# A change to a kernel

A Trainium2 kernel in raw Bass. Each change is traced through the code before it is run; then its result is given, and at the end why.

## The inputs

From the reference program:

~~~python
kernel_name = 'mk_gnn_preln_d1_gnn_r64_127d04'
~~~

The reference program's inputs, by name, type and shape:

~~~text
x: float32 [100000, 128]
src: int32 [25000]
dst: int32 [25000]
edge_weight: float32 [25000]
L0_gnn_W1: float32 [128, 256]
L0_gnn_b1: float32 [256]
L0_gnn_Wrel2: float32 [256, 256]
L0_gnn_brel2: float32 [256]
L0_gnn_Wroot2: float32 [256, 256]
L0_gnn_Wrel3: float32 [256, 128]
L0_gnn_brel3: float32 [128]
L0_gnn_Wroot3: float32 [256, 128]
L0_gnn_g0: float32 [128]
L0_gnn_be0: float32 [128]
L0_gnn_g1: float32 [256]
L0_gnn_be1: float32 [256]
L0_gnn_g2: float32 [256]
L0_gnn_be2: float32 [256]
L0_gnn_g3: float32 [128]
L0_gnn_be3: float32 [128]
~~~

## The kernel

This version passes the check below. Parts that the changes do not touch are left out, as marked.

~~~python
from contextlib import ExitStack
import concourse.bass as bass
from concourse import mybir
FP = mybir.dt.float32
FR = mybir.dt.float32r
BF = mybir.dt.bfloat16
I32 = mybir.dt.int32
ALU = mybir.AluOpType
ACT = mybir.ActivationFunctionType
AXIS = mybir.AxisListType
P = 125
C = 128
G = 8
W = P * G
EG = 4
CW = P * EG
CH = W // CW
NS = 4
ES = 2
QS = 4
QG = EG // 2
ROWS_A = 112
# ... lines 23 to 25 left out
class Phase:
# ... lines 27 to 30 left out
    def sb(self, name, shape, dt=FP):
        return self.memory.enter_context(self.nc.sbuf_tensor(f"{self.name}_{name}", shape, dt))
    def pb(self, name, banks):
        return self.memory.enter_context(self.nc.psum_tensor(f"{self.name}_{name}", [128, banks, 512], FP))
    def sem(self, name):
        s = self.memory.enter_context(self.nc.semaphore(f"{self.name}_{name}"))
        self.sems.append(s)
        return s
    def slots(self, name, n):
        return [self.sem(f"{name}{j}") for j in range(n)]
# ... lines 41 to 43 left out
    def __exit__(self, kind, *rest):
        if kind is None:
            self.ctx.__exit__(None, None, None)
            if self.sems:
                with self.nc.Block() as block:
                    @block.gpsimd
                    def _(pool):
# ... lines 51 to 53 left out
        return False
def wait_use(eng, sem, i, per=1, upto=None, base=0):
# ... lines 56 to 62 stand in the diff
    most = max(slots for slots, _ in streams)
    extra = max(-(-lag // slots) for slots, stages in streams for lag, _ in stages)
    def round_(i):
        for turn in range(most):
            for slots, stages in streams:
                if (turn + 1) * slots % most:
                    continue
                j = (turn + 1) * slots // most - 1
                for lag, step in stages:
# ... lines 72 to 78 stand in the diff
        with eng.Fori(peeled, rounds) as i:
# ... lines 80 to 91 stand in the diff
    @block.sync
    def _(sp):
        run(sp, "sync")
    @block.gpsimd
    def _(pool):
        run(pool, "gpsimd")
    @block.scalar
    def _(act):
        run(act, "scalar")
    @block.tensor
    def _(pe):
        run(pe, "tensor")
    @block.vector
    def _(dve):
        run(dve, "vector")
def before(i, j, d, slots):
    return i - (d - j + slots - 1) // slots if d > j else i, (j - d) % slots
def build(nc, x, src, dst, ew, prm, out):
    N, E = x.shape[0], src.shape[0]
    NT = N // W
    EC = E // CW
    ET = E // P
    TB = -(-ET // 128)
    TR = ET // TB
    tile_rows = lambda row: row.rearrange("(b t p) -> t b p", b=TB, p=P)
    DI, EI = NT // NS, EC // ES
# ... lines 118 to 120 left out
    BN = NT * CH + EC
    def dram(name, shape, dt=FP):
        return nc.dram_tensor(name, shape, dt, kind="Internal").ap()
# ... lines 124 to 134 stand in the diff
    r_isrc = dram("row_inv_deg_src", (E,))
    r_rdst = dram("row_rsqrt_deg_dst", (E,))
    r_neg_edge = dram("row_neg_edge", (E,), BF)
# ... lines 138 to 141 left out
    with keep:
        def sb(name, shape, dt=FP):
            return keep.enter_context(nc.sbuf_tensor(name, shape, dt))
        ident = sb("ident", [128, 128])
# ... lines 146 to 152 left out
        bias = [None] + [sb(f"bias{n}", [C, k]) for n, k in ((1, 2), (2, 2), (3, 1))]
# ... lines 154 to 156 left out
        sca = [sb(f"bn_scale{n}", [C, k]) for n, k in enumerate((1, 2, 2, 1))]
        sft = [sb(f"bn_shift{n}", [C, k]) for n, k in enumerate((1, 2, 2, 1))]
# ... lines 159 to 167 stand in the diff
        front = keep.enter_context(ExitStack())
        def front_sb(name, shape, dt=FP):
            return front.enter_context(nc.sbuf_tensor(name, shape, dt))
# ... lines 171 to 176 left out
        dst_c = front_sb("dst_cols", [P, ET], I32)
        msrc = front_sb("map_src", [P, ET, 2])
        gathered = {key: [keep.enter_context(nc.semaphore(f"sw_{key}{j}")) for j in range(QS)]
                    for key in ("ln", "map_out", "map_in", "src", "out")}
        stood = {"ln": 0, "src": 0}
        with Phase(nc, "setup") as ph:
# ... lines 183 to 189 stand in the diff
            pos_i = ph.sb("pos_i", [P, ET], I32)
            same = ph.sb("same", [P, ET])
# ... lines 192 to 198 left out
            last_sum = ph.sb("last_sum", [P, 1])
            pos_n = ph.sb("pos_n", [P, ET])
# ... lines 201 to 207 stand in the diff
            pst2 = ph.pb("ps2", 1)
            pst3 = ph.pb("ps3", 1)
            pst4 = ph.pb("ps4", 3)
            rows_i, rows_f = ph.sb("rows_i", [TR, 3, TB, P], I32), ph.sb("rows_f", [TR, 3, TB, P])
            rows_in, rows_ready, turned = ph.sem("rows_in"), ph.sem("rows_ready"), ph.sem("turned")
            counted = ph.sem("counted")
            block = ph.start()
            @block.sync
            def _(sp):
# ... lines 217 to 222 left out
                sp.dma_start(dn_b[0:P - 1, :], dst[1:E - ET + 1].rearrange("(p t) -> p t", t=ET)).then_inc(edge_in, 16)
                sp.dma_start(dn_b[P - 1:P, 0:ET - 1], dst[E - ET + 1:E].rearrange("(a t) -> a t", a=1)).then_inc(edge_in, 16)
                sp.dma_start(rows_i[:, 0, :, :], tile_rows(src)).then_inc(rows_in, 16)
                sp.dma_start(rows_i[:, 1, :, :], tile_rows(dst)).then_inc(rows_in, 16)
                sp.dma_start(w1[:, 0, :], prm["W1"]).then_inc(wl, 16)
                for t, name in ((wroot[2], "Wroot2"), (wroot[3], "Wroot3"), (wrel[2], "Wrel2"), (wrel[3], "Wrel3")):
                    sp.dma_start(t[:, :, :], prm[name].rearrange("(k p) n -> p k n", p=C)).then_inc(wl, 16)
                vectors = [(bias[1], "b1"), (bias[2], "brel2"), (bias[3], "brel3")]
# ... lines 231 to 238 stand in the diff
                sp.dma_start(flat(r_same), same_row[:, :]).then_inc(ob, 16)
                sp.dma_start(flat(r_rdst), root[:, :]).then_inc(ob, 16)
# ... lines 241 to 243 left out
                sp.dma_start(node_map[0:N, :].rearrange("(p n) c -> p n c", p=P), blank[:, :, :]).then_inc(ob, 16)
# ... lines 245 to 266 left out
            def _(pe):
                pe.wait_ge(cst, 10)
                pe.wait_ge(ds, 4)
                pe.matmul(pst[0:1, 0, 0:P], pa[:, ET - 1:ET], ident[0:P, 0:P], start=True, stop=True).then_inc(ps_, 1)
                pe.matmul(pst2[0:1, 0, 0:P], sc[:, ET - 1:ET], ident[0:P, 0:P], start=True, stop=True).then_inc(ps_, 1)
# ... lines 272 to 278 stand in the diff
                        ins = pe.transpose(pst4[0:P, n, b * TR:(b + 1) * TR], rows_f[:, n, b, :], ident[0:TR, 0:TR])
                    ins.then_inc(turned, 1)
            @block.vector
            def _(dve):
                done = [0]
                def link(ins):
                    done[0] += 1
                    ins.then_inc(ds, 1)
                    dve.wait_ge(ds, done[0])
# ... lines 288 to 316 left out
                link(dve.tensor_tensor(dif[:, :], dif[:, :], last[:, :], ALU.mult))
                link(dve.tensor_tensor(sidx[:, :], dif[:, :], pos_n[:, :], ALU.add))
                link(dve.tensor_scalar(neg[:, :], last[:, :], -MASK, MASK, ALU.mult, ALU.add))
# ... lines 320 to 331 stand in the diff
                    if n == 2:
                        dve.wait_ge(ob, 16 * 8)
                        dve.tensor_copy(rows_f[:, 2, :, :], rows_i[:, 2, :, :]).then_inc(rows_ready, 1)
                    dve.wait_ge(turned, n + 1)
                    dve.tensor_copy(t[:, :], pst4[0:P, n, 0:ET])
        assert DI == EI
# ... lines 338 to 344 stand in the diff
            bw = gb * P
            base = 0 if dense else stood["ln"]
            got = ph.slots(f"{name}_rows", slots) if dense else gathered["ln"]
# ... lines 348 to 354 stand in the diff
            sm, df, q, ve, nm, rs, nb = (ph.sb(f"{name}_{n}", [P, slots, groups])
                                         for n in ("sum", "dif", "q", "ve", "nmean", "rstd", "nbias"))
            xn = ph.sb(f"{name}_xn", [P, slots, groups, C])
            ho = ph.sb(f"{name}_ho", [C, slots, groups * P])
            ps, bank0, ring = banks_at
            l_mom, l_nrm, l_turn, l_relu = (0, 2, 3, 4) if dense else (2, 3, 4, 5)
            parts = 32 if dense else 16 * groups
            rounds = DI if dense else EI
# ... lines 363 to 366 left out
            def sync(sp):
# ... lines 368 to 372 left out
                def store(i, j):
# ... lines 374 to 377 left out
                    wait_use(sp, rl[j], i, banks)
                    sp.dma_start(to.rearrange("c a w -> c (a w)"), ho[:, j, :]).then_inc(sto[j], 16)
                def end():
                    for j in range(slots):
                        sp.wait_ge(sto[j], 16 * rounds)
                return slots, ([(0, load)] if dense else []) + [(l_relu + 3, store)], end
# ... lines 384 to 391 stand in the diff
                        pool.indirect_dma_start(xt[:, j, g, :], None, x[:, :],
                                                bass.IndirectOffsetOnAxis(ap=cols[:, j, g:g + 1], axis=0)).then_inc(got[j], 16)
                def scale(i, j):
                    wait_use(pool, var[j], i)
                    pool.tensor_tensor(rs[:, j, :], ve[:, j, :], mhalf[0:P, 0:groups], ALU.pow).then_inc(rsq[j], 1)
                return slots, [] if dense else [(0, gather), (l_mom, scale)], None
            def vector(dve):
# ... lines 399 to 461 left out
                def column_stats(i, j):
                    for b in range(banks):
                        wait_use(dve, rl[j], i, banks, b + 1)
                        dve.sem_inc(gate, 1)
                        dve.bn_stats(stats[:, 0, (i * slots + j) * banks + b, :], ho[:, j, b * CW:(b + 1) * CW]).then_inc(st[j], 1)
                return slots, ([(0, first_moments), (2, scales)] if dense else
# ... lines 468 to 480 stand in the diff
                    for g in range(groups):
                        ins = act.activation(xn[:, j, g, :], xt[:, j, g, :], ACT.Identity,
                                             bias=nb[:, j, g:g + 1], scale=rs[:, j, g:g + 1])
                    ins.then_inc(hn[j], 1)
                def relu(i, j):
                    wait_use(act, sto[j], i - 1, 16)
                    if with_stats:
                        wait_use(act, st[j], i - 1, banks)
# ... lines 489 to 497 stand in the diff
                    i2, j2 = before(i, j, ring, slots)
                    wait_use(pe, rl[j2], i2, banks)
                    for b in range(banks):
                        for g in range(gb):
                            ins = pe.transpose(ps[:, bank(j, b), g * P:(g + 1) * P], xn[:, j, b * gb + g, :], ident[0:P, 0:P])
                        ins.then_inc(tr[j], 1)
# ... lines 504 to 515 left out
                def end():
                    for j in range(QS):
                        pool.wait_ge(sem[j], 16 * QG * EI)
# ... lines 519 to 551 left out
        def dense_layer(ph, n, kb, mb, h_in, h_out, ps):
# ... lines 553 to 556 left out
            st, sto, gate = ph.slots("dn_stat", NS), ph.slots("dn_stored", NS), ph.sem("dn_gate")
            spl = ph.slots("dn_split", NS)
            split = n == 2
            ahead = late + split
            hi = ph.sb("dn_hi", [C, NS, kb, W])
            if split:
                top, rest = (ph.sb(f"dn_{x}", [C, 2, kb, W], FR) for x in ("top", "rest"))
            ho = ph.sb("dn_ho", [C, NS, mb, W])
# ... lines 565 to 570 stand in the diff
                    k = i * NS + j
                    sp.dma_start(hi[:, j, :, :], h_in[k]).then_inc(got[j], 16)
                    if masked:
                        sp.dma_start(mk[:, j, :], masks_dense[k]).then_inc(got[j], 16)
# ... lines 575 to 584 stand in the diff
                    if split:
                        wait_use(pe, spl[j], i, 2 * kb * CH)
                    for u in range(per):
                        m, c = divmod(u, CH)
                        if u >= 2:
                            wait_use(pe, rl[j], i, per, u - 1)
                        else:
                            i1, j1 = before(i, j, 1, NS)
# ... lines 593 to 600 left out
                            terms = [(a[:, k, mc], b[:, k, cc]) for k in range(kb) for a, b in
                                     ((w_top, top[:, j % 2]), (w_top, rest[:, j % 2]), (w_rest, top[:, j % 2]))]
# ... lines 603 to 619 stand in the diff
                        m, c = divmod(u, CH)
                        wait_use(dve, rl[j], i, per, u + 1)
                        dve.sem_inc(gate, 1)
                        dve.bn_stats(stats[:, m, (i * NS + j) * CH + c, :], ho[:, j, m, c * CW:(c + 1) * CW]).then_inc(st[j], 1)
                return NS, [(ahead + 1, statistics)], None
            def vector_split(dve):
                def parts(i, j):
# ... lines 627 to 639 left out
        def edge_layer(ph, n, ps, slots):
# ... lines 641 to 672 left out
            if n == 2:
                inv = ph.sb("ed_inv", [C, slots, CW])
                ag = ph.sb("ed_rel", [C, slots, 2, CW])
            if n < 3:
                tb = ph.sb("ed_rows", [P, slots, EG, kb * C])
# ... lines 678 to 683 stand in the diff
            h_src = (hsi, in_a, 16 + 16 * (n == 2)) if n == 1 else (ho_s, rl_s, 2)
            def line(row, k):
                return by_chunk(row)[k].broadcast_to([C, CW])
            def sync(sp):
                def load_source(i, j):
                    k = i * slots + j
                    wait_use(sp, aff[j] if n == 1 else mm_s[j], i - 1, kb if n == 1 else 2)
# ... lines 691 to 693 left out
                def load_rows(i, j):
                    k = i * slots + j
                    if n == 1:
                        wait_use(sp, dz[j], i - 1, 4)
                    else:
                        wait_use(sp, scn[j], i - 1, kb)
                    sp.sem_inc(gate_l, 1)
                    sp.dma_start(ss[:, j, :], line(r_same, k)).then_inc(in_b[j], 16)
                    sp.dma_start(cf[:, j, :], line(r_coef, k)).then_inc(in_b[j], 16)
                    if n == 1:
                        sp.dma_start(rd[:, j, :], line(r_rdst, k)).then_inc(in_b[j], 16)
# ... lines 705 to 723 left out
            def tensor(pe):
                def turn(i, j):
                    wait_use(pe, gat[j], i, 16 * EG, base=base)
                    i1, j1 = before(i, j, 1, slots)
                    wait_use(pe, zz[j1], i1, 2)
                    for g in range(EG):
                        ins = pe.transpose(ps[:, BG, g * P:(g + 1) * P], tg[:, j, g, :], ident[0:P, 0:P])
                    ins.then_inc(tu[j], 1)
# ... lines 732 to 781 left out
                def table(half):
                    def turn_rows(i, j):
                        if half == 0:
                            i1, j1 = before(i, j, 1, slots)
                            wait_use(pe, ev_t[j1], i1, halves)
                            if n == 1:
                                wait_use(pe, dz[j], i, 4, 1)
                            else:
                                wait_use(pe, ev_r[j], i, 2)
                        else:
                            wait_use(pe, ev_t[j], i, halves, half)
                        for g in range(hg):
                            for k in range(kb):
                                e = (half * hg + g) * P
# ... lines 796 to 802 stand in the diff
                stages += [(l_src, source)] if n > 1 else []
                stages += [(l_rel, rel)] if n == 2 else []
                return slots, stages, None
            def vector(dve):
# ... lines 807 to 848 left out
                stages = [(l_dst, statistics)]
# ... lines 850 to 852 left out
            def scalar(act):
                def store_source(i, j):
                    wait_use(act, rl_s[j], i, 2)
                    act.dma_start(hs[1][i * slots + j], ho_s[:, j, :, :]).then_inc(sto_s[j], 16)
# ... lines 857 to 869 stand in the diff
                            act.wait_ge(sto_s[j], 16 * rounds)
                def source_affine(i, j):
                    wait_use(act, in_a[j], i, 32)
                    act.activation(hsi[:, j, 0, :], hsi[:, j, 0, :], ACT.Identity, bias=sft[0][:, 0:1], scale=sca[0][:, 0:1]).then_inc(za[j], 1)
                def source_relu(i, j):
                    wait_use(act, aff[j], i - 1, kb)
# ... lines 876 to 881 left out
                def affine(i, j):
                    src_t, src_sem, src_n = h_src
                    wait_use(act, scn[j], i - 1, kb)
                    for k in range(kb):
                        wait_use(act, src_sem[j], i, src_n, src_n if n == 1 else k + 1)
                        act.activation(xa[:, j, k, :], src_t[:, j, k, :], ACT.Identity, bias=sft[n - 1][:, k:k + 1],
                                       scale=sca[n - 1][:, k:k + 1]).then_inc(aff[j], 1)
                    if n == 1:
                        wait_use(act, in_c[j], i, n_c)
                        act.activation(hd_in[:, j, 0, :], hd_in[:, j, 0, :], ACT.Identity, bias=sft[0][:, 0:1],
                                       scale=sca[0][:, 0:1]).then_inc(da[j], 1)
                def rel_out(i, j):
                    wait_use(act, tr[j], i - 1, halves)
                    for m in range(2):
                        wait_use(act, mm_r[j], i, 2, m + 1)
                        act.activation(ag[:, j, m, :], ps[:, BD + m, 0:CW], ACT.Copy).then_inc(ev_r[j], 1)
                def table_out(half):
                    def rows_out(i, j):
                        if half == 0:
                            wait_use(act, sto_t[j], i - 1, 32)
                        wait_use(act, tr[j], i, halves, half + 1)
                        act.activation(tb[:, j, half * hg:(half + 1) * hg, :],
# ... lines 904 to 916 stand in the diff
                stages += [(l_src, source_relu)] if n > 1 else []
                stages += [(l_src if n > 1 else l_sum, affine)]
                stages += [(l_rel, rel_out)] if n == 2 else []
                stages += [(l_src + 1, store_source)] if n == 2 else []
# ... lines 921 to 927 stand in the diff
            steps_to_var = 10 if n >= 2 else 7
            with Phase(nc, f"fold{n}") as ph:
                s, pwd, pd = ph.sem("steps"), ph.sem("pow"), ph.sem("bias")
                mv = ph.sb("mv", [C, blocks, 2])
                t1, t2, t3 = (ph.sb(f"t{k}", [C, blocks]) for k in (1, 2, 3))
                ps = ph.pb("ps", 2)
# ... lines 934 to 957 left out
                    def link(ins):
                        done[0] += 1
                        ins.then_inc(s, 1)
                        dve.wait_ge(s, done[0])
# ... lines 962 to 1031 left out
        def source_rows():
            with Phase(nc, "sources") as ph:
                rows, pos_io, steps = ph.sem("rows"), ph.sem("positions_io"), ph.sem("steps")
# ... lines 1035 to 1063 left out
                def _(pe):
                    pe.wait_ge(steps, 4)
# ... lines 1066 to 1149 stand in the diff
            side_by_side(ph, DI, [layer_norm(ph, "ln_src", QS, QG, src_c, hs[0], (ps, 4, 2), False), map_scatter(ph),
                                  layer_norm(ph, "ln_dense", NS, G, None, h0, (ps, 0, 2), True)])
# ... lines 1152 to 1158 stand in the diff
            side_by_side(ph, EC // E1S, [edge_layer(ph, 1, ph.pb("ps", 8), E1S)])
        fold(1, 2, BN, wroot[2], wfold[2], bias[2], bfold[2])
        front.close()
        with Phase(nc, "l2") as ph:
            ps = ph.pb("ps", 8)
            splitting, dense = dense_layer(ph, 2, 2, 2, h1, h2, ps)
            side_by_side(ph, DI, [splitting, edge_layer(ph, 2, ps, ES), dense])
        fold(2, 2, BN, wroot[3], wfold[3], bias[3], bfold[3])
        with Phase(nc, "l3") as ph:
            ps = ph.pb("ps", 8)
# ... lines 1169 to 1178 stand in the diff
    from concourse.bass_utils import run_bass_kernel_spmd as run
    nc = bacc.Bacc("TRN2", target_bir_lowering=False, num_devices=1)
# ... lines 1181 to 1191 left out
~~~

## The check

Each version is built for the chip and then run in the instruction-level simulator with its race detector on. The run must end, and the outputs must be finite and agree with the reference within bounds. A version can fail by a data race, a semaphore race, a deadlock, NaN or inf, wrong values, a read of memory that it has not written, or a refusal by the build. The simulator fills memory that was never written with NaN and refuses most reads of bytes that still belong to an earlier tile. The race detector takes semaphore waits and drains, with what follows from them, as order. Queue order serves between TensorE's matmuls and transposes, except in the row-tile case below; on another engine it does not order a compute instruction's write after an earlier compute instruction's read, whatever the distance. It also counts as data races, when nothing orders them, two engines on one PSUM bank and 32-partition quadrant, reads included; two matmuls from different row tiles of one tiling mode into one bank and quadrant; and two Pool instructions in which different Q7 cores both read or both write the same 16 partitions, the cores being counted from each operand's start partition. A wait on an engine's compute instruction covers its earlier compute instructions. Most reads of SBUF or PSUM bytes last written under another tensor's name are refused, padding included.

## Change 1, to the kernel above

~~~diff
--- before.py
+++ after.py
@@ -56,7 +56,7 @@
     if isinstance(i, int) and i < 0:
         return
     eng.wait_ge(sem, i * per + (base + (per if upto is None else upto)))
-def pipeline(eng, rounds, streams):
+def pipeline(eng, rounds, streams, unrolled=False):
     streams = [x for x in streams if x[1]]
     if not streams:
         return
@@ -72,7 +72,7 @@
                     at, slot = before(i, j, lag, slots)
                     if not isinstance(at, int) or 0 <= at < rounds:
                         step(at, slot)
-    peeled = min(extra + 1, rounds)
+    peeled = rounds if unrolled else min(extra + 1, rounds)
     for i in range(peeled):
         round_(i)
     if peeled < rounds:
@@ -80,12 +80,12 @@
             round_(i)
     for i in range(rounds, rounds + extra):
         round_(i)
-def side_by_side(ph, rounds, works):
+def side_by_side(ph, rounds, works, unrolled=()):
     block = ph.start()
     def run(eng, name):
         parts = [w[name](eng) for w in works if name in w]
         if parts:
-            pipeline(eng, rounds, [(slots, stages) for slots, stages, _ in parts])
+            pipeline(eng, rounds, [(slots, stages) for slots, stages, _ in parts], name in unrolled)
             for _, _, end in parts:
                 if end:
                     end()
@@ -124,11 +124,12 @@
     h0 = dram("h0_dense", (NT, C, 1, W))
     h1 = dram("h1_dense", (NT, C, 2, W))
     h2 = dram("h2_dense", (NT, C, 2, W))
-    h3 = dram("h3_dense", (NT, C, 1, W))
+    h3 = dram("h3_rows", (N + E, C))
+    h3_tiles = h3[0:N, :].rearrange("(t p g) c -> t p g c", p=P, g=G)
+    h3_dst = dram("h3_dst_rows", (EC, P, EG, C))
     hs = [dram(f"h{n}_src", (EC, C, k, CW)) for n, k in ((0, 1), (1, 2), (2, 2))]
-    hd = [dram(f"h{n}_dst", (EC, C, k, CW)) for n, k in ((0, 1), (1, 2), (2, 2), (3, 1))]
+    hd = [dram(f"h{n}_dst", (EC, C, k, CW)) for n, k in ((0, 1), (1, 2), (2, 2))]
     tab = [None] + [dram(f"agg_rows{n}", (E + P, k * C)) for n, k in ((1, 1), (2, 2))]
-    x_dst = dram("x_dst", (E // P // QG, P, QG, C))
     node_map = dram("node_map", (N + E, 2))
     r_same = dram("row_same", (E,), BF)
     r_msg = dram("row_msg", (E,))
@@ -159,9 +160,9 @@
         stats = sb("bn_stats_all", [C, 2, BN, 6])
         pos_c = sb("pos_cols", [P, ET], I32)
         out_c = sb("out_cols", [P, ET], I32)
-        rounds_first = sb("rounds_first", [1, EI], I32)
+        chunks_of = sb("chunks_of_round", [1, DI], I32)
         mhalf = sb("minus_half", [128, G])
-        ones = sb("ones", [P, 128])
+        ones = sb("ones", [128, 128])
         zeros_c = sb("zeros_c", [128, 1])
         neg_share = sb("neg_share_of_dst", [128, 1])
         quiet = [None, None, sb("quiet2", [C, 2]), sb("quiet3", [C, 1])]
@@ -183,7 +184,7 @@
             wl, cst = ph.sem("weights_in"), ph.sem("constants")
             edge_in, fill = ph.sem("edges_in"), ph.sem("filled")
             ds, ps_, ob = ph.sem("dve_steps"), ph.sem("pe_steps"), ph.sem("rows_out")
-            last_in = ph.sem("last_nodes_in")
+            first_in, compared = ph.sem("first_nodes_in"), ph.sem("compared")
             d_b = ph.sb("dst_b", [P, ET], I32)
             dp_b = ph.sb("dst_prev", [P, ET], I32)
             dn_b = ph.sb("dst_next", [P, ET], I32)
@@ -201,7 +202,8 @@
             dif = ph.sb("dif", [P, ET])
             neg = ph.sb("neg_edge", [P, ET], BF)
             deg, root, halves = (ph.sb(n, [P, ET]) for n in ("degree", "rsqrt_degree", "halves"))
-            last_node, last_f, count = ph.sb("last_node", [1, EI], I32), ph.sb("last_node_f", [1, EI]), ph.sb("rounds", [1, EI])
+            first_node, first_f = ph.sb("first_node", [1, EC], I32), ph.sb("first_node_f", [1, EC])
+            below, count = ph.sb("below", [1, DI, EC]), ph.sb("count", [1, DI])
             same_row = ph.sb("same_row", [P, ET], BF)
             blank = ph.sb("map_blank", [P, N // P, 2])
             pst = ph.pb("ps", 1)
@@ -231,8 +233,8 @@
                 vectors += [(gam[n], f"g{n}") for n in range(4)] + [(bet[n], f"be{n}") for n in range(4)]
                 for t, name in vectors:
                     sp.dma_start(t[:, :], prm[name].rearrange("(k p) -> p k", p=C), allow_slow_non_contiguous=True).then_inc(wl, 16)
-                sp.dma_start(last_node[:, :], dst.rearrange("(o g e) -> o g e", o=1, g=EI)[:, :, E // EI - 1],
-                             allow_slow_non_contiguous=True).then_inc(last_in, 16)
+                sp.dma_start(first_node[:, :], dst.rearrange("(o k e) -> o k e", o=1, k=EC)[:, :, 0],
+                             allow_slow_non_contiguous=True).then_inc(first_in, 16)
                 sp.wait_ge(wl, 16 * (5 + len(vectors)))
                 sp.wait_ge(ds, 29)
                 flat = lambda r: r.rearrange("(p t) -> p t", t=ET)
@@ -272,7 +274,7 @@
                 pe.wait_ge(ds, 7)
                 pe.matmul(pst3[0:P, 0, 0:1], crow[0:1, 0:P], ident[0:1, 0:1], start=True, stop=True).then_inc(ps_, 1)
                 pe.wait_ge(counted, 1)
-                pe.matmul(pst[0:128, 0, 0:1], ones[:, :], last_sum[:, :], start=True, stop=True).then_inc(ps_, 1)
+                pe.matmul(pst[0:128, 0, 0:1], ones[0:P, :], last_sum[:, :], start=True, stop=True).then_inc(ps_, 1)
                 for n, ready in ((0, 1), (1, 1), (2, 2)):
                     pe.wait_ge(rows_ready, ready)
                     for b in range(TB):
@@ -320,12 +322,13 @@
                 dve.tensor_reduce(last_sum[:, :], last[:, :], AXIS.X, ALU.add).then_inc(counted, 1)
                 dve.wait_ge(ps_, 4)
                 dve.tensor_scalar(neg_share[:, :], pst[0:128, 0, 0:1], -1.0 / N, None, ALU.mult).then_inc(counted, 1)
-                dve.wait_ge(last_in, 16)
-                link(dve.tensor_copy(last_f[:, :], last_node[:, :]))
-                link(dve.tensor_scalar(count[:, :], last_f[:, :], 0.0, None, ALU.mult))
-                for n in range(1, DI):
-                    link(dve.scalar_tensor_tensor(count[:, :], last_f[:, :], float(n * NS * W), count[:, :], ALU.is_ge, ALU.add))
-                link(dve.tensor_copy(rounds_first[:, :], count[:, :]))
+                dve.wait_ge(first_in, 16)
+                link(dve.tensor_copy(first_f[:, :], first_node[:, :]))
+                for r in range(DI):
+                    dve.tensor_scalar(below[:, r, :], first_f[:, :], float((r + 1) * NS * W), None, ALU.is_lt).then_inc(compared, 1)
+                dve.wait_ge(compared, DI)
+                link(dve.tensor_reduce(count[:, :], below[:, :, :], AXIS.X, ALU.add))
+                link(dve.tensor_scalar(chunks_of[:, :], count[:, :], 1.0, None, ALU.max))
                 dve.wait_ge(rows_in, 32)
                 dve.tensor_copy(rows_f[:, 0:2, :, :], rows_i[:, 0:2, :, :]).then_inc(rows_ready, 1)
                 for n, t in enumerate((src_c, dst_c, out_c)):
@@ -338,7 +341,7 @@
         x_tiles = x.rearrange("(t p g) c -> t p g c", p=P, g=G)
         masks_dense = r_neg_node.rearrange("(t g) p -> t (g p)", g=G).rearrange("(t o) w -> t o w", o=1)
         by_chunk = lambda row: row.rearrange("(k o w) -> k o w", o=1, w=CW)
-        def layer_norm(ph, name, slots, groups, idx, dest, banks_at, with_stats, keep_rows=None):
+        def layer_norm(ph, name, slots, groups, idx, dest, banks_at, with_stats):
             dense = idx is None
             banks = max(groups * P // CW, 1)
             gb = groups // banks
@@ -348,7 +351,7 @@
             copied, gate = ph.slots(f"{name}_copied", slots), ph.sem(f"{name}_gate")
             mom, var, nrm, hn = (ph.slots(f"{name}_{n}", slots) for n in ("moments", "variance", "scales", "normalised"))
             tr, rl, sto, step = (ph.slots(f"{name}_{n}", slots) for n in ("transposed", "relu", "stored", "step"))
-            st, rsq, kept = (ph.slots(f"{name}_{n}", slots) for n in ("stat", "rsqrt", "kept"))
+            st, rsq = (ph.slots(f"{name}_{n}", slots) for n in ("stat", "rsqrt"))
             xt = ph.sb(f"{name}_x", [P, slots, groups, C])
             cols = ph.sb(f"{name}_idx", [P, slots, groups], I32)
             bs = ph.sb(f"{name}_bs", [P, slots, groups, 6])
@@ -384,8 +387,6 @@
             def gpsimd(pool):
                 def gather(i, j):
                     wait_use(pool, hn[j], i - 1)
-                    if keep_rows is not None:
-                        wait_use(pool, kept[j], i - 1, 32)
                     wait_use(pool, copied[j], i)
                     pool.sem_inc(gate, 1)
                     for g in range(groups):
@@ -468,13 +469,6 @@
                                [(0, indices), (l_nrm, shift), (l_mom, moments), (l_mom, variance)]) + (
                     [(5, column_stats)] if with_stats else []), None
             def scalar(act):
-                def keep_as_is(i, j):
-                    wait_use(act, got[j], i, parts, base=base)
-                    act.dma_start(keep_rows[i * slots + j][0:ROWS_A], xt[0:ROWS_A, j, :, :]).then_inc(kept[j], 16)
-                    act.dma_start(keep_rows[i * slots + j][ROWS_A:P], xt[ROWS_A:P, j, :, :]).then_inc(kept[j], 16)
-                def end():
-                    for j in range(slots):
-                        act.wait_ge(kept[j], 32 * rounds)
                 def normalise(i, j):
                     wait_use(act, nrm[j - j % 2 if dense else j], i)
                     wait_use(act, tr[j], i - 1, banks)
@@ -489,9 +483,7 @@
                     for b in range(banks):
                         wait_use(act, tr[j], i, banks, b + 1)
                         act.activation(ho[:, j, b * bw:(b + 1) * bw], ps[:, bank(j, b), 0:bw], ACT.Relu).then_inc(rl[j], 1)
-                if keep_rows is None:
-                    return slots, [(l_nrm, normalise), (l_relu, relu)], None
-                return slots, [(l_nrm, keep_as_is), (l_nrm, normalise), (l_relu, relu)], end
+                return slots, [(l_nrm, normalise), (l_relu, relu)], None
             def tensor(pe):
                 def turn(i, j):
                     wait_use(pe, hn[j], i)
@@ -565,6 +557,11 @@
             masked = n == 1
             ins_of = 32 if masked else 16
             mk = ph.sb("dn_mask", [1, NS, W], BF) if masked else None
+            in_rows = n == 3
+            if in_rows:
+                turned, out_rows = ph.slots("dn_turned", NS), ph.slots("dn_rows", NS)
+                rows = ph.sb("dn_rows_out", [P, NS, G, C])
+                ROWS_BANK = 6
             def sync(sp):
                 def load(i, j):
                     wait_use(sp, mm[j], i - 1, per)
@@ -575,10 +572,14 @@
                 def store(i, j):
                     wait_use(sp, rl[j], i, per)
                     sp.dma_start(h_out[i * NS + j], ho[:, j, :, :]).then_inc(sto[j], 16)
+                def store_rows(i, j):
+                    wait_use(sp, out_rows[j], i, CH)
+                    sp.dma_start(h3_tiles[i * NS + j, 0:ROWS_A], rows[0:ROWS_A, j, :, :]).then_inc(sto[j], 16)
+                    sp.dma_start(h3_tiles[i * NS + j, ROWS_A:P], rows[ROWS_A:P, j, :, :]).then_inc(sto[j], 16)
                 def end():
                     for j in range(NS):
-                        sp.wait_ge(sto[j], 16 * DI)
-                return NS, [(late, load), (ahead + 3, store)], end
+                        sp.wait_ge(sto[j], (32 if in_rows else 16) * DI)
+                return NS, [(late, load), (ahead + 4, store_rows) if in_rows else (ahead + 3, store)], end
             def tensor(pe):
                 def products(i, j):
                     wait_use(pe, got[j], i, ins_of)
@@ -603,17 +604,36 @@
                         for t, (a, b) in enumerate(terms):
                             ins = pe.matmul(o, a, b, start=t == 0 and not masked, stop=t == len(terms) - 1)
                         ins.then_inc(mm[j], 1)
-                return NS, [(ahead, products)], None
+                def turn_rows(i, j):
+                    i1, j1 = before(i, j, 1, NS)
+                    for c in range(CH):
+                        wait_use(pe, rl[j], i, per, c + 1)
+                        wait_use(pe, out_rows[j1], i1, CH, c + 1)
+                        for g in range(EG):
+                            e = c * CW + g * P
+                            ins = pe.transpose(ps[0:P, ROWS_BANK + c, g * C:(g + 1) * C], ho[:, j, 0, e:e + P], ident[:, :])
+                        ins.then_inc(turned[j], 1)
+                return NS, [(ahead, products)] + ([(ahead + 1, turn_rows)] if in_rows else []), None
             def scalar(act):
                 def relu(i, j):
-                    wait_use(act, sto[j], i - 1, 16)
+                    if in_rows:
+                        wait_use(act, turned[j], i - 1, CH)
+                    else:
+                        wait_use(act, sto[j], i - 1, 16)
                     wait_use(act, st[j], i - 1, per)
                     for u in range(per):
                         m, c = divmod(u, CH)
                         wait_use(act, mm[j], i, per, u + 1)
                         act.activation(ho[:, j, m, c * CW:(c + 1) * CW], ps[:, u % 2, 0:CW],
                                        ACT.Relu, bias=bf[:, m:m + 1]).then_inc(rl[j], 1)
-                return NS, [(ahead, relu)], None
+                def rows_out(i, j):
+                    wait_use(act, sto[j], i - 1, 32)
+                    for c in range(CH):
+                        wait_use(act, turned[j], i, CH, c + 1)
+                        act.activation(rows[:, j, c * EG:(c + 1) * EG, :],
+                                       ps[0:P, ROWS_BANK + c, 0:EG * C].rearrange("p (g c) -> p g c", g=EG),
+                                       ACT.Copy).then_inc(out_rows[j], 1)
+                return NS, [(ahead, relu)] + ([(ahead + 2, rows_out)] if in_rows else []), None
             def vector(dve):
                 def statistics(i, j):
                     for u in range(per):
@@ -678,6 +698,9 @@
                 tiles = tab[n][0:E, :].rearrange("(t g p) c -> t p g c", p=P, g=EG)
                 halves = kb
                 hg = EG // halves
+            else:
+                turned, out_rows = ph.slots("ed_dst_turned", slots), ph.slots("ed_dst_rows", slots)
+                er = ph.sb("ed_rows_out", [P, slots, EG, C])
             BS, BD, BT, BG = 3, 5, 7, 2
             n_b = 48 if n == 1 else 32
             n_c = 32
@@ -796,7 +819,14 @@
                                 ins = pe.transpose(ps[0:P, BT, (g * kb + k) * C:(g * kb + k + 1) * C], ag[:, j, k, e:e + P], ident[:, :])
                         ins.then_inc(tr[j], 1)
                     return turn_rows
-                stages = [(l_dst, table(0))] if n < 3 else []
+                def turn_dst(i, j):
+                    wait_use(pe, rl_d[j], i)
+                    i1, j1 = before(i, j, 1, slots)
+                    wait_use(pe, out_rows[j1], i1)
+                    for g in range(EG):
+                        ins = pe.transpose(ps[0:P, BG, g * C:(g + 1) * C], ho_d[:, j, 0, g * P:(g + 1) * P], ident[:, :])
+                    ins.then_inc(turned[j], 1)
+                stages = [(l_dst, table(0))] if n < 3 else [(l_dst + 1, turn_dst)]
                 stages += [(l_dst, dst)]
                 stages += [(l_dst, table(1))] if n == 2 else []
                 stages += [(l_turn, turn)] if n == 2 else []
@@ -857,13 +887,21 @@
                 def store_dst(i, j):
                     wait_use(act, rl_d[j], i, mb)
                     act.dma_start(hd[n][i * slots + j], ho_d[:, j, :, :]).then_inc(sto_d[j], 16)
+                def rows_out(i, j):
+                    wait_use(act, turned[j], i)
+                    wait_use(act, sto_d[j], i - 1, 32)
+                    act.activation(er[:, j, :, :], ps[0:P, BG, 0:EG * C].rearrange("p (g c) -> p g c", g=EG), ACT.Copy).then_inc(out_rows[j], 1)
+                def store_rows(i, j):
+                    wait_use(act, out_rows[j], i)
+                    act.dma_start(h3_dst[i * slots + j][0:ROWS_A], er[0:ROWS_A, j, :, :]).then_inc(sto_d[j], 16)
+                    act.dma_start(h3_dst[i * slots + j][ROWS_A:P], er[ROWS_A:P, j, :, :]).then_inc(sto_d[j], 16)
                 def store_table(i, j):
                     wait_use(act, ev_t[j], i, halves)
                     act.dma_start(tiles[i * slots + j][0:ROWS_A], tb[0:ROWS_A, j, :, :]).then_inc(sto_t[j], 16)
                     act.dma_start(tiles[i * slots + j][ROWS_A:P], tb[ROWS_A:P, j, :, :]).then_inc(sto_t[j], 16)
                 def end():
                     for j in range(slots):
-                        act.wait_ge(sto_d[j], 16 * rounds)
+                        act.wait_ge(sto_d[j], (16 if n < 3 else 32) * rounds)
                         if n < 3:
                             act.wait_ge(sto_t[j], 32 * rounds)
                         if n == 2:
@@ -904,13 +942,16 @@
                                        ps[0:P, BT, 0:hg * kb * C].rearrange("p (g c) -> p g c", g=hg), ACT.Copy).then_inc(ev_t[j], 1)
                     return rows_out
                 def dst_relu(i, j):
-                    wait_use(act, sto_d[j], i - 1, 16)
+                    if n < 3:
+                        wait_use(act, sto_d[j], i - 1, 16)
+                    else:
+                        wait_use(act, turned[j], i - 1)
                     wait_use(act, st_d[j], i - 1, mb)
                     b = bias[1] if n == 1 else bfold[n]
                     for m in range(mb):
                         wait_use(act, mm_d[j], i, mb, m + 1)
                         act.activation(ho_d[:, j, m, :], ps[:, BD + m, 0:CW], ACT.Relu, bias=b[:, m:m + 1]).then_inc(rl_d[j], 1)
-                stages = [(l_dst, table_out(0))] if n < 3 else []
+                stages = [(l_dst, table_out(0))] if n < 3 else [(l_out + 1, rows_out)]
                 stages += [(l_dst, dst_relu)]
                 stages += [(l_dst, table_out(1))] if n == 2 else []
                 stages += [(l_turn, source_affine)] if n == 2 else []
@@ -921,7 +962,7 @@
                 stages += [(l_out, store_table)] if n < 3 else []
                 if n == 1:
                     stages = stages[-2:-1] + stages[:-2] + stages[-1:]
-                return slots, stages + [(l_out, store_dst)], end
+                return slots, stages + [(l_out, store_dst) if n < 3 else (l_out + 2, store_rows)], end
             return dict(sync=sync, gpsimd=gpsimd, tensor=tensor, vector=vector, scalar=scalar)
         def fold(n, blocks, groups, weight, folded, b_in, b_out, masks=False):
             ratio = groups * CW / N
@@ -1066,84 +1107,85 @@
                     for b in range(TB):
                         ins = pe.transpose(pt[0:P, 0, b * TR:(b + 1) * TR], rows_f[:, b, :], ident[0:TR, 0:TR])
                     ins.then_inc(turned, 1)
-        def output(ph, name, slots, groups, bank0, ps):
-            dense = name == "od"
-            banks = max(groups // EG, 1)
-            gb = groups // banks
-            rounds = DI if dense else EI
-            h_in = h3 if dense else hd[3]
-            got, gx = ph.slots(f"{name}_in", slots), ph.slots(f"{name}_x", slots)
-            aff, tr, sm = (ph.slots(f"{name}_{n}", slots) for n in ("affine", "turned", "summed"))
-            sto, gate = dense_stored, ph.sem(f"{name}_gate")
-            hi = ph.sb(f"{name}_hi", [C, slots, groups * P])
-            xt = ph.sb(f"{name}_xt", [P, slots, groups, C])
-            ot = ph.sb(f"{name}_ot", [P, slots, groups, C]) if dense else None
-            out_rows = out[0:N, :].rearrange("(t p g) c -> t p g c", p=P, g=G)
+        def output(ph):
+            RS = 8
+            in_h, in_x, summed, stored = (ph.slots(f"out_{n}", NS) for n in ("h", "x", "summed", "stored"))
+            scaled, shifted = ph.slots("out_scaled", NS), ph.slots("out_shifted", NS)
+            back, put, placed = ph.slots("out_back", RS), ph.slots("out_put", RS), ph.sem("out_placed")
+            diag_made, spread, rows_made = ph.sem("out_diag"), ph.sem("out_spread"), ph.sem("out_rows_made")
+            ht, xt, ot = (ph.sb(f"out_{n}", [P, NS, G, C]) for n in ("ht", "xt", "ot"))
+            er = ph.sb("out_er", [P, RS, EG * C])
+            diag, line = ph.sb("out_diag", [C, 2, C]), ph.sb("out_line", [P, 2, 1, C])
+            ps = ph.pb("out_ps", 1)
+            out_tiles = out[0:N, :].rearrange("(t p g) c -> t p g c", p=P, g=G)
             def sync(sp):
                 def load(i, j):
-                    k = i * slots + j
-                    wait_use(sp, tr[j], i - 1, banks)
-                    h = h_in[k] if dense else h_in[i * ES + j // 2][:, :, j % 2 * QG * P:(j % 2 + 1) * QG * P]
-                    sp.dma_start(hi[:, j, :], h.rearrange("c a w -> c (a w)")).then_inc(got[j], 16)
-                    wait_use(sp, sm[j], i - 1, banks)
-                    if dense:
-                        sp.dma_start(xt[0:ROWS_A, j, :, :], x_tiles[k, 0:ROWS_A]).then_inc(gx[j], 16)
-                        sp.dma_start(xt[ROWS_A:P, j, :, :], x_tiles[k, ROWS_A:P]).then_inc(gx[j], 16)
-                    else:
-                        sp.dma_start(xt[0:ROWS_A, j, :, :], x_dst[k, 0:ROWS_A]).then_inc(gx[j], 16)
-                        sp.dma_start(xt[ROWS_A:P, j, :, :], x_dst[k, ROWS_A:P]).then_inc(gx[j], 16)
+                    k = i * NS + j
+                    wait_use(sp, summed[j], i - 1)
+                    sp.dma_start(xt[0:ROWS_A, j, :, :], x_tiles[k, 0:ROWS_A]).then_inc(in_x[j], 16)
+                    sp.dma_start(xt[ROWS_A:P, j, :, :], x_tiles[k, ROWS_A:P]).then_inc(in_x[j], 16)
+                def load_rows(i, j):
+                    k = i * NS + j
+                    if j == 0:
+                        needed = sp.value_load(chunks_of[0:1, i:i + 1], min_val=1, max_val=EC)
+                        sp.wait_ge(placed, needed)
+                    sp.dma_start(ht[0:ROWS_A, j, :, :], h3_tiles[k, 0:ROWS_A]).then_inc(in_h[j], 16)
+                    sp.dma_start(ht[ROWS_A:P, j, :, :], h3_tiles[k, ROWS_A:P]).then_inc(in_h[j], 16)
                 def store(i, j):
-                    k = i * slots + j
-                    wait_use(sp, sm[j], i, banks)
-                    sp.dma_start(out_rows[k, 0:ROWS_A], ot[0:ROWS_A, j, :, :]).then_inc(sto[j], 16)
-                    sp.dma_start(out_rows[k, ROWS_A:P], ot[ROWS_A:P, j, :, :]).then_inc(sto[j], 16)
+                    k = i * NS + j
+                    wait_use(sp, summed[j], i)
+                    sp.dma_start(out_tiles[k, 0:ROWS_A], ot[0:ROWS_A, j, :, :]).then_inc(stored[j], 16)
+                    sp.dma_start(out_tiles[k, ROWS_A:P], ot[ROWS_A:P, j, :, :]).then_inc(stored[j], 16)
                 def end():
-                    for j in range(slots):
-                        sp.wait_ge(sto[j], 32 * rounds)
-                return slots, [(0, load)] + ([(slots - 1, store)] if dense else []), end if dense else None
+                    for j in range(NS):
+                        sp.wait_ge(stored[j], 32 * DI)
+                return NS, [(0, load), (1, load_rows), (NS - 1, store)], end
+            def scalar(act):
+                def end():
+                    for k in range(EC + RS):
+                        j = k % RS
+                        if k >= RS:
+                            act.wait_ge(put[j], 16 * EG * (k // RS))
+                            act.sem_inc(placed, 1)
+                        if k < EC:
+                            act.dma_start(er[0:ROWS_A, j, :], h3_dst[k][0:ROWS_A].rearrange("p g c -> p (g c)")).then_inc(back[j], 16)
+                            act.dma_start(er[ROWS_A:P, j, :], h3_dst[k][ROWS_A:P].rearrange("p g c -> p (g c)")).then_inc(back[j], 16)
+                return NS, [], end
             def gpsimd(pool):
                 def end():
-                    per = ET // rounds
-                    for g in range(rounds):
-                        for j in range(slots):
-                            pool.wait_ge(sm[j], g + 1)
-                        first = pool.value_load(rounds_first[0:1, g:g + 1], min_val=0, max_val=DI - 1)
-                        for s in dense_stored:
-                            pool.wait_ge(s, first * 32 + 32)
-                        pool.sem_inc(gate, 1)
-                        for t in range(g * per, (g + 1) * per):
-                            pool.indirect_dma_start(out[:, :], bass.IndirectOffsetOnAxis(ap=out_c[:, t:t + 1], axis=0),
-                                                    rows_dst[:, t, :], None).then_inc(gathered["out"][0], 16)
-                    pool.wait_ge(gathered["out"][0], 16 * ET)
-                return slots, [], None if dense else end
-            def scalar(act):
-                def affine(i, j):
-                    wait_use(act, got[j], i, 16)
-                    act.activation(hi[:, j, :], hi[:, j, :], ACT.Identity, bias=sft[3][:, 0:1], scale=sca[3][:, 0:1]).then_inc(aff[j], 1)
-                return slots, [(0, affine)], None
+                    for k in range(EC):
+                        j = k % RS
+                        pool.wait_ge(back[j], 32 * (k // RS + 1))
+                        for g in range(EG):
+                            t = k * EG + g
+                            pool.indirect_dma_start(h3[:, :], bass.IndirectOffsetOnAxis(ap=out_c[:, t:t + 1], axis=0),
+                                                    er[:, j, g * C:(g + 1) * C], None).then_inc(put[j], 16)
+                    for j in range(RS):
+                        pool.wait_ge(put[j], 16 * EG * len(range(j, EC, RS)))
+                return NS, [], end
             def tensor(pe):
-                def turn(i, j):
-                    wait_use(pe, aff[j], i)
-                    i2, j2 = before(i, j, 2, slots)
-                    wait_use(pe, sm[j2], i2, banks)
-                    for b in range(banks):
-                        for g in range(gb):
-                            e = (b * gb + g) * P
-                            ins = pe.transpose(ps[0:P, bank0 + (j % 2) * banks + b, g * C:(g + 1) * C], hi[:, j, e:e + P], ident[:, :])
-                        ins.then_inc(tr[j], 1)
-                return slots, [(0, turn)], None
+                pe.wait_ge(diag_made, 2)
+                for n in range(2):
+                    ins = pe.matmul(ps[0:P, 0, n * C:(n + 1) * C], ones[:, 0:P], diag[:, n, :], start=True, stop=True)
+                ins.then_inc(spread, 1)
+                return NS, [], None
             def vector(dve):
+                dve.tensor_scalar(diag[:, 0, :], ident[:, :], sca[3][:, 0:1], None, ALU.mult).then_inc(diag_made, 1)
+                dve.tensor_scalar(diag[:, 1, :], ident[:, :], sft[3][:, 0:1], None, ALU.mult).then_inc(diag_made, 1)
+                dve.wait_ge(spread, 1)
+                dve.tensor_copy(line[:, :, 0, :], ps[0:P, 0, 0:2 * C].rearrange("p (n c) -> p n c", n=2)).then_inc(rows_made, 1)
+                dve.wait_ge(rows_made, 1)
+                def scale(i, j):
+                    wait_use(dve, in_h[j], i, 32)
+                    dve.tensor_tensor(ht[:, j, :, :], ht[:, j, :, :], line[:, 0, :, :].broadcast_to([P, G, C]), ALU.mult).then_inc(scaled[j], 1)
+                    wait_use(dve, in_x[j], i, 32)
+                    dve.tensor_tensor(xt[:, j, :, :], xt[:, j, :, :], line[:, 1, :, :].broadcast_to([P, G, C]), ALU.add).then_inc(shifted[j], 1)
                 def add(i, j):
-                    wait_use(dve, gx[j], i, 32)
-                    if dense:
-                        wait_use(dve, sto[j], i - 1, 32)
-                    for b in range(banks):
-                        wait_use(dve, tr[j], i, banks, b + 1)
-                        part = slice(b * gb, (b + 1) * gb)
-                        rows = ot[:, j, part, :] if dense else rows_dst[:, bass.ds((i * slots + j) * groups, groups), :]
-                        dve.tensor_tensor(rows, ps[0:P, bank0 + (j % 2) * banks + b, 0:gb * C].rearrange("p (g c) -> p g c", g=gb),
-                                          xt[:, j, part, :], ALU.add).then_inc(sm[j], 1)
-                return slots, [(0, add)], None
+                    wait_use(dve, stored[j], i - 1, 32)
+                    wait_use(dve, scaled[j], i)
+                    wait_use(dve, shifted[j], i)
+                    dve.tensor_tensor(ot[:, j, :, :], ht[:, j, :, :], xt[:, j, :, :], ALU.add).then_inc(summed[j], 1)
+                return NS, [(1, scale), (2, add)], None
             return dict(sync=sync, gpsimd=gpsimd, scalar=scalar, tensor=tensor, vector=vector)
         with Phase(nc, "norm") as ph:
             ps = ph.pb("ps", 6)
@@ -1152,7 +1194,7 @@
         fold(0, 1, NT * CH, w1, wfold[1], bias[1], bfold[1], masks=True)
         with Phase(nc, "l1") as ph:
             ps = ph.pb("ps", 6)
-            side_by_side(ph, DI, [layer_norm(ph, "ln_dst", QS, QG, dst_c, hd[0], (ps, 4, 2), False, x_dst),
+            side_by_side(ph, DI, [layer_norm(ph, "ln_dst", QS, QG, dst_c, hd[0], (ps, 4, 2), False),
                                   map_gather(ph), dense_layer(ph, 1, 1, 2, h0, h1, ps)])
         source_rows()
         with Phase(nc, "l1_edges") as ph:
@@ -1169,10 +1211,7 @@
             side_by_side(ph, DI, [edge_layer(ph, 3, ps, ES), dense_layer(ph, 3, 2, 1, h2, h3, ps)])
         fold(3, 1, BN, None, None, None, None)
         with Phase(nc, "out") as ph:
-            ps = ph.pb("ps", 6)
-            rows_dst = ph.sb("rows_dst", [P, ET, C])
-            dense_stored = ph.slots("od_stored", NS)
-            side_by_side(ph, DI, [output(ph, "od", NS, G, 0, ps), output(ph, "oe", QS, QG, 4, ps)])
+            side_by_side(ph, DI, [output(ph)], unrolled=("sync",))
 def kernel(**inputs):
     import numpy as np
     import concourse.bacc as bacc
~~~

### Trace

1. The diff, hunk by hunk.
- `pipeline` and `side_by_side`: `unrolled` sets `peeled = rounds`.
- DRAM: `h3` becomes rows (N+E, C); `h3_tiles` and `h3_dst` are added; `x_dst` and `hd[3]` go.
- Kept SBUF: `chunks_of` [1, DI] replaces `rounds_first`; `ones` becomes [128, 128].
- Setup: `first_node`, `first_f`, `below`, `count`; semaphores `first_in`, `compared`; the old matmul slices `ones[0:P, :]`.
- `layer_norm`: `keep_rows` and `kept` go.
- Dense layer 3: `turn_rows`, `rows_out`, `store_rows`; banks 6 and 7; `rows`, 16 KiB.
- Edge layer 3: `turn_dst`, `rows_out`, `store_rows`; bank `BG` = 2; `er`, 4 KiB.
- `output` is rewritten: scatter into `h3`, reload, scale and add, with SP unrolled.

2. Setup counts. `first_node` takes dst[500k], EC values. DVE waits `first_in` 16, and `link` orders `first_f` before its readers. DI comparisons write disjoint rows of `below`, and `dve.wait_ge(compared, DI)` precedes the reduction, whose output [1, DI] is linked before `chunks_of`. Does the altered number of links disturb `sp.wait_ge(ds, 29)`? The old tail had DI+2 links and the new one has three. Part of the earlier count is left out. The tail comes after the `neg` link, and the old tail's length varied with DI, so a fixed 29 fits only the links ahead of it. The exact count is not visible.

3. `ones`. The old matmul contracts over P rows through `ones[0:P, :]`, which matches `last_sum`. The new one uses all 128 rows with `diag`. The fill of `ones` is left out, so whether rows 125 to 127 are written is not printed; a whole-tensor fill would cover them.

4. `kept` removed. Its waits were the gather's wait and the ACT end wait. The gather still waits `hn[j], i - 1`. Normalise is the last reader of `xt` and follows the DVE moments through `nrm`. Normalise gets the gather's completion through DVE. `ln_src` ran with `keep_rows=None`, the identical path. Nothing else waits on `kept`.

5. Dense layer 3, layout. The dense norm turns group g of x's tile into columns g*125+p, which are node t*1000+p*8+g. `turn_rows` takes e = c*500+g*125 and `rows_out` puts it at group c*4+g. `h3_tiles` is (t p g), so each row lands on its own node. A transpose of [128, 125] gives [125, 128], and four fill 512 fp32, one bank.

6. Dense layer 3, order. Bank 6+c is rewritten after `wait_use(pe, out_rows[j1], i1, CH, c + 1)`, hence after ACT has read the previous unit. `ho` is rewritten after `turned[j], i - 1` and `st`. `rows` is rewritten after `sto[j]` at 32 per use, and two DMAs of 16 give that. Unit 0 skips the waits with i1 = -1; unit 4 waits slot 0 at 2 turned and 32 stored; the last round ends at 32*DI.

7. Can the lags deadlock? At dense position q, PE does products(q-a), then turn_rows(q-a-1), which needs rows_out(q-a-2) on ACT at q. ACT does relu(q-a), which needs only products at q, then rows_out(q-a-2), whose transposes PE issued at q-1. SP stores unit r-4 at r+a, while rows_out(r) comes at r+a+2. No cycle.

8. Banks in l3. Dense products use `ps[:, u % 2]`, banks 0 and 1. Edge source starts at BS = 3 with two blocks, dst is BD = 5 with mb = 1, BT is for n < 3, and `turn` on BG and `rel` on BD+1 are for n == 2. Banks 2, 6 and 7 are free as far as printed.

9. Edge layer 3. turn_dst(r) waits rl_d(r) and out_rows of the previous unit; dst_relu(r) waits turned(r-2), and statistics too. rows_out waits sto_d at 32 per use, and store_rows waits out_rows. Lag question: at PE position q, turn_dst(q-l_dst-1) needs rows_out(q-l_dst-2), at ACT position q+l_out-l_dst-1. With l_out = l_dst+1 that is q, and `rows_out` is first in the ACT list, ahead of `dst_relu`, so no cycle. With l_out = l_dst+2 dst_relu at q would need a later ACT item and hang. The definitions of the lags are left out. A store one step behind its relu is consistent with `l_src + 1` for store_source.

10. Across streams, every engine runs edge stages before dense ones at each turn. PE's edge part needs only ACT's first edge item of that turn, and ACT's dense part needs only PE items already ahead of it. This adds no cycle.

11. Output, scatter ring. ACT loads chunk k into slot k%8 after `put[j]` reaches 64*(k//8). For k = 8 that is 64, chunk 0's four DMAs. Pool waits back at 32*(k//8+1), two halves. Refilling `er` follows `put`, and a new put follows `back`, so neither count can be met by another chunk's increments. `placed` rises once per finished chunk in order and reaches EC at k = EC+7. Column t = 4k+g of `out_c` holds edge t*125+p, matching `h3_dst[k]` [p, g]. Indices are a node for the last edge and N+position otherwise, unique and inside N+E rows.

12. Reads of `h3`. Round r reads nodes below (r+1)*4000, and `chunks_of[r]` counts chunks whose first dst is below that. Could an uncounted chunk write such a node? With ascending dst, which the last-edge test and the old `rounds_first` logic imply, its first node is already at or above the bound. The last round requires at most EC, so `placed` suffices. The Trainium skill (DMA: Bandwidth & Descriptors) makes the completion semaphore the only order between dependent DMAs; here put, placed and SP's wait form that chain. `value_load` gets integer i because SP is unrolled: range(DI), then one drain round.

13. SBUF slots. load(i, j) waits `summed[j], i - 1` before load_rows(i, j) on the same queue, so both xt and ht are free. Scale waits in_h and in_x at 32 per use; add waits stored, scaled and shifted; store waits summed. SP at p does load(p), load_rows(p-1), store(p-3). DVE does scale(p-1), add(p-2). Unit p-4 finished earlier, so no cycle. End waits 32*DI.

14. Scale rows. ones.T @ diag gives sca[c] in all 125 rows and sft[c] in the next 128 columns. The second `start=True` clears bits, not data, per the Trainium skill (PSUM). `diag_made` 2, `spread` 1 and `rows_made` 1 order the chain. The result is h*scale + x + shift, the old value; an edge row lands on its dst node, whose x row equals the old gathered one.

15. Space. Output holds 48+16 KiB plus small tiles, where `rows_dst` stood. L3 adds 20 KiB, but lacks l2's 32 KiB of split tiles and half of its `ho`. `below` is DI*EC*4 bytes; the old `rows_dst` at 2 KiB per chunk bounds EC near 100, so it stays moderate.

16. Weighing. No printed line gives a certain fault. The riskiest new access is the reload of `h3` during the scatter, closed by `sp.wait_ge(placed, needed)`. The remaining doubts are the unseen l_out lag and the unseen fill of `ones`. The forecast is a pass.

Verdict before the run: it passes the check (chance of passing: 79 in 100).

### Result

The version passed the check.

## Why change 1 passed

A near version deadlocked:

~~~text
DeadlockException: Deadlock detected!
simulate(): machine quiescent with 14 timeline(s) still parked — deadlock:
  Core 0: ACT waits for PE, PE waits for ACT.
  The program has branches, so an instruction said to be still to come may never run.
  Core 0: ACT is stuck at I-9798 (Activation, kernel.py:953): l3_ed_dst_product0 (Sem161) is 1 and must be >= 2. PE I-10340 (Matmult, kernel.py:803) would add 1, but comes 9 instructions after I-10329, where PE is stuck; 3 more instructions would add to it.
[cut]
~~~

From that version to this one:

~~~diff
--- before.py
+++ after.py
@@ -952,5 +952,5 @@
                         wait_use(act, mm_d[j], i, mb, m + 1)
                         act.activation(ho_d[:, j, m, :], ps[:, BD + m, 0:CW], ACT.Relu, bias=b[:, m:m + 1]).then_inc(rl_d[j], 1)
-                stages = [(l_dst, table_out(0))] if n < 3 else []
+                stages = [(l_dst, table_out(0))] if n < 3 else [(l_out + 1, rows_out)]
                 stages += [(l_dst, dst_relu)]
                 stages += [(l_dst, table_out(1))] if n == 2 else []
@@ -960,5 +960,5 @@
                 stages += [(l_rel, rel_out)] if n == 2 else []
                 stages += [(l_src + 1, store_source)] if n == 2 else []
-                stages += [(l_out, store_table)] if n < 3 else [(l_out + 1, rows_out)]
+                stages += [(l_out, store_table)] if n < 3 else []
                 if n == 1:
                     stages = stages[-2:-1] + stages[:-2] + stages[-1:]
~~~

The easiest break is the loop between PE and ACT in edge layer 3. `turn_dst` leads the PE stages and waits `wait_use(pe, out_rows[j1], i1)`, so unit 1 waits for `rows_out` of unit 0. In the same turn PE then issues the products of unit 2 in `dst`, and ACT's `dst_relu` of unit 2 waits for them.

The passing list starts with `[(l_out + 1, rows_out)]`. ACT therefore copies unit 0 out before it reaches that `dst_relu`, PE is released, and the products follow.

The near version puts `rows_out` after `dst_relu`, with only `store_rows` behind it. ACT stops in `dst_relu`: `l3_ed_dst_product0` is 1 and must be 2, which is unit 2 in slot 0 of two. The increment comes 9 instructions after the place where PE is stuck. The printed message cuts off PE's own wait; it is likely `out_rows` of unit 0. Each engine issues in program order, so neither can pass its wait.

The lag definitions are left out. One run deadlocks and the other passes, which fits `l_out` = `l_dst` + 1: a smaller `l_out` would run the copy a turn earlier, a larger one would hang both versions.

The rule, from the code and the message: with equal turns, the order inside the stage list decides.

On a chip. No chip run of this version is shown, and a pass in the simulator leaves that open.

The trace in hindsight. Step 9 decided it: it found that `rows_out` standing ahead of `dst_relu` breaks the cycle, though step 16 ranked the `h3` reload as riskier.

Step 10, "every engine runs edge stages before dense ones at each turn", is false: with 2 slots against 4, `if (turn + 1) * slots % most` skips the edge stream on two of four turns. Its conclusion holds.

Step 15, "l2's 32 KiB of split tiles", is false: `top` and `rest` take 16,000 bytes each, 31.25 KiB together.

Steps 3, 8, 9 and 12 rested on left-out lines: the fill of `ones`, the edge layer's bank use, the lags and the ascending `dst`. The result settles these for the check; that the lag equals `l_dst` + 1 follows from the two runs together.

To carry over. When a stage is added to in-order engine queues that wait on each other, work out which unit each stage handles in the same turn. Then check that the stage releasing the other engine stands in the list before the one that waits for that engine's later work.
